# A change to a kernel

A Trainium2 kernel in raw Bass. Each change is traced through the code before it is run; then its result is given, and at the end why.

## The inputs

The reference program's inputs, by name, type and shape:

~~~text
x: float32 [32, 128, 256]
ctx_1024: float32 [32, 128, 256]
L0_attn_Wq: float32 [256, 256]
L0_attn_bq: float32 [256]
L0_attn_Wk: float32 [256, 256]
L0_attn_bk: float32 [256]
L0_attn_Wv: float32 [256, 256]
L0_attn_bv: float32 [256]
L0_attn_Wo: float32 [256, 256]
L0_attn_bo: float32 [256]
L0_xattn_Wq: float32 [256, 256]
L0_xattn_bq: float32 [256]
L0_xattn_Wk: float32 [256, 256]
L0_xattn_bk: float32 [256]
L0_xattn_Wv: float32 [256, 256]
L0_xattn_bv: float32 [256]
L0_xattn_Wo: float32 [256, 256]
L0_xattn_bo: float32 [256]
L0_ffn_router_w: float32 [8, 256]
L0_ffn_expert_weights: float32 [8, 256, 256]
~~~

## The kernel

This version passes the check below. Parts that the changes do not touch are left out, as marked.

~~~python
from contextlib import ExitStack
import concourse.bass as bass
from concourse import mybir
F32 = mybir.dt.float32
F32R = mybir.dt.float32r
ACT = mybir.ActivationFunctionType
ALU = mybir.AluOpType
AX = mybir.AxisListType
P = 128
EPS = 1e-5
TOP_EPS = 1e-6
WINDOW = 128
MASKED = 1e30
# ... lines 14 to 30 stand in the diff
    BATCHES, TOK, D = x.shape
    EX = router.shape[0]
    HEADS = 16
    HD = D // HEADS
    C = D // P
    NG = BATCHES // PAIR
    PLACES = 4
    ROWS = PLACES * HD
    UNITS = HEADS // 2
    FUNITS = PAIR * EX // 2
    TOK2 = PAIR * TOK
# ... lines 42 to 46 left out
    def active(i, stage):
        return not isinstance(i, int) or 0 <= i - stage < NG
    STAGE_OF = {n: stage for n, stage, _ in BANK_USERS}
    BANK_OF = {n: k for n, _, k in BANK_USERS}
    def nth(i, name):
        return i - STAGE_OF[name] + 1
    def bank_of(name):
        return BANK_OF[name]
    def freed(i, name):
        g = i - STAGE_OF[name]
        unit = int(name[1:]) if name[1:].isdigit() else 0
        if name in emptied:
            return emptied[name], g + 1
        if name == "attended":
            return o2_divided, g + 1
        if name == "logits":
# ... lines 63 to 69 left out
        return (first_summed, second_scaled)[unit % 2], EX * g + 2 * (unit // 2 + 1)
    def freed_before(i, name):
        at = [n for n, _, _ in BANK_USERS].index(name)
        if not isinstance(i, int):
            back = next(k for k in range(1, len(BANK_USERS) + 1) if BANK_USERS[at - k][2] == BANK_OF[name])
            return freed(i if back <= at else i - 1, BANK_USERS[at - back][0])
        before = [(k, p) for k in range(i + 1) for p, (_, stage, to) in enumerate(BANK_USERS)
                  if (k, p) < (i, at) and to == BANK_OF[name] and active(k, stage)]
        return freed(before[-1][0], BANK_USERS[before[-1][1]][0]) if before else (r_exped, 0)
    def wait(eng, sem, value):
        if not isinstance(value, int) or value > 0:
            eng.wait_ge(sem, value)
    def wait_alone(eng, sem, value):
        if not isinstance(value, int) or value > 0:
# ... lines 84 to 86 left out
    with stack:
# ... lines 88 to 93 left out
        names = ["q1", "k1", "v1", "o1", "q2", "k2", "v2", "o2"]
        w_dram = dict(zip(names, [wq1, wk1, wv1, wo1, wq2, wk2, wv2, wo2]))
        w_scale = {n: {"q1": SCALE1, "k1": SCALE1, "q2": SCALE2, "k2": -1.0}.get(n, 1.0) for n in names}
        W = {n: sb(f"w_{n}", [P, 2, C, D], F32R) for n in names[:7]}
        W["o2"] = sb("w_o2", [P, 2, PAIR, C, D], F32R)
        WE = sb("w_experts", [P, 2, C, EX * D], F32R)
        router_t = sb("router_t", [P, 2, C, EX], F32R)
        b_dram = {"q1": bq1, "k1": bk1, "q2": bq2, "k2": bk2}
# ... lines 102 to 105 left out
        R_AT = {"v1": 0, "o1": 1, "v2": 2, "o2": 3}
# ... lines 107 to 109 left out
        falling = sb("falling", [P, PAIR, EX])
# ... lines 111 to 121 left out
        v1 = sb("v1", [P, PAIR, D])
        v2_flat = sb("v2", [P, PAIR * HEADS * 2 * HD])
        v2_by_head = v2_flat[:].rearrange("p (b e k) -> p b e k", b=PAIR, e=HEADS)
        o1 = sb("o1", [P, PAIR, D])
        o2 = sb("o2", [P, PAIR, D])
# ... lines 127 to 148 left out
        r_exp = sb("r_exp", [P, PAIR, EX])
        r_sum = sb("r_sum", [P, PAIR])
        r_rsum = sb("r_rsum", [P, PAIR])
        r_p = sb("r_p", [P, PAIR, EX])
        r_rest = sb("r_rest", [P, PAIR, EX])
        r_eq = sb("r_eq", [P, PAIR, EX])
        r_key = sb("r_key", [P, PAIR, EX])
        r_first = sb("r_first", [P, PAIR])
        r_hot = [sb(f"r_hot{j}", [P, PAIR, EX]) for j in range(2)]
# ... lines 158 to 162 left out
        r_wh = [r_eq, sb("r_wh1", [P, PAIR, EX])]
        r_c = sb("r_c", [P, PAIR, EX])
# ... lines 165 to 168 left out
        w_raw.update({"k2": x1[:], "v2": x1_o2[:]})
        o2_raw = [h[2][:], x2[:]]
        router_raw = o1[0:EX, 0, :]
# ... lines 172 to 181 left out
        attended = bank[:, BANK_OF["attended"], :]
        logits = bank[:, BANK_OF["logits"], 0:PAIR * EX].rearrange("p (b e) -> p b e", b=PAIR)
        router_ps = small[:, 128:128 + C * EX].rearrange("p (c e) -> p c e", c=C)
# ... lines 185 to 193 left out
        turned_names = ["turn_ctx", "turn_h1", "turn_o1", "turn_h2", "turn_h3"]
        filled = {n: sem(f"filled_{n}") for n in turned_names + ["turn_r"] + names}
        rounded = {n: sem(f"rounded_{n}") for n in turned_names + list(b_dram)}
        emptied = {n: sem(f"emptied_{n}") for n in turned_names + names}
# ... lines 198 to 212 left out
        emptied["turn_r"] = r_turned
        o2_high, o2_split = sem("o2_high"), sem("o2_split")
        logits_ready, r_maxed, r_exped = sem("logits_ready"), sem("r_maxed"), sem("r_exped")
        r_step, r_tail, routed, bias_routed = sem("r_step"), sem("r_tail"), sem("routed"), sem("bias_routed")
        expert_ready, base_ready, first_summed, second_scaled, second_summed = (
            sem("expert_ready"), sem("base_ready"), sem("first_summed"), sem("second_scaled"), sem("second_summed"))
        passed = {e: sem(f"passed_{n}") for n, e in (("sp", nc.sync.engine), ("pool", nc.gpsimd.engine), ("dve", nc.vector.engine))}
        block = stack.enter_context(nc.Block())
        def e_half(part, k):
            return WE[:, part, k // 2, k % 2 * EX * D // 2:(k % 2 + 1) * EX * D // 2]
# ... lines 223 to 231 left out
        def w_source(n):
            if n == "o2":
# ... lines 234 to 237 left out
        def w_out(n, part):
            if n == "o2":
# ... lines 240 to 253 left out
        def _(sp):
            with nc.allow_non_contiguous_dma("biases by channel, once"):
# ... lines 256 to 262 left out
                for n, b in (("v1", bv1), ("o1", bo1), ("v2", bv2), ("o2", bo2)):
# ... lines 264 to 272 left out
            for k in range(2 * C):
                c, some = k // 2, slice(k % 2 * EX // 2, (k % 2 + 1) * EX // 2)
# ... lines 275 to 282 left out
            def lay_heads(i, g, n, split, target, freed, count=UNITS):
                wait_alone(sp, rounded[n], nth(i, n))
# ... lines 285 to 288 left out
                wait_alone(sp, emptied[n], nth(i, n))
# ... lines 290 to 292 left out
            def iteration(i):
                gp, gs, gc, gr, ge = i - PROJECT, i - SELF, i - CROSS, i - ROUTE, i - EXPERTS
                def lay_k2():
                    if active(i, CROSS):
                        lay_heads(i, gc, "k2", k_split, ks2, cross_scored)
                def lay_q2():
                    if active(i, CROSS):
                        lay_heads(i, gc, "q2", q_split, qs2, cross_scored)
                def lay_k1():
                    if active(i, PROJECT):
                        lay_heads(i, gp, "k1", k_split, ks1_in, k1_laid, 1)
                def lay_q1():
                    if active(i, PROJECT):
                        lay_heads(i, gp, "q1", q_split, qs1, self_scored)
                def load_context():
                    if active(i, SELF):
                        if active(i, CROSS):
                            wait_alone(sp, filled["turn_ctx"], nth(i, "turn_ctx"))
# ... lines 311 to 316 left out
                def spread_w():
                    if active(i, SELF):
# ... lines 319 to 325 left out
                def store():
                    if active(i, EXPERTS):
                        wait_alone(sp, first_summed, EX * (ge + 1))
                        wait_alone(sp, second_summed, EX * (ge + 1))
                        sp.dma_start(out_g[ge], y).then_inc(stored, 16)
# ... lines 331 to 346 left out
        def _(pool):
# ... lines 348 to 357 left out
            for e in range(EX):
                nc.gpsimd.memset(falling[:, :, e:e + 1], float(EX - e)).then_inc(falling_ready, 1)
            nc.gpsimd.memset(minus_half[:], -0.5).then_inc(falling_ready, 1)
            pool.wait_ge(falling_ready, EX + 1)
# ... lines 362 to 375 left out
            def iteration(i):
                gp, gs, gc, gr, ge = i - PROJECT, i - SELF, i - CROSS, i - ROUTE, i - EXPERTS
                def deviation3():
                    if active(i, ROUTE):
# ... lines 380 to 383 left out
                def deviation2():
                    if active(i, SELF):
                        invert_deviation(1, gs)
                def residual2():
                    if active(i, CROSS):
                        pool.wait_ge(x1_ready, gc + 1)
                        wait(pool, x2_ready, gc)
                        add_bias(x1_o2, x1, "o2").then_inc(x1_o2_ready, 1)
                def residual1():
                    if active(i, PROJECT):
                        if isinstance(i, int) and i == PROJECT:
                            pool.wait_ge(bias_in, 4 * 16)
                        pool.wait_ge(x_loaded, 16 * (gp + 1))
                        wait(pool, x1_ready, gp)
                        add_bias(x_o1, x_in, "o1").then_inc(x_o1_ready, 1)
                def sum_second():
                    if not active(i, EXPERTS):
                        return
                    pool.wait_ge(base_ready, ge + 1)
                    for e in range(EX):
                        pool.wait_ge(second_scaled, EX * ge + e + 1)
                        if e:
                            pool.wait_ge(second_summed, EX * ge + e)
                        nc.gpsimd.tensor_tensor(y[:, 1, :], y[:, 1, :], scaled[:, e % 4, :], ALU.add)\
                            .then_inc(second_summed, 1)
                def clear_v2():
                    if isinstance(i, int) and i == PROJECT:
                        pool.wait_ge(w_low, 8 + 2 * C)
                        nc.gpsimd.memset(v2_flat[:], 0.0).then_inc(zeros_ready, 1)
                def clear_operands():
                    if isinstance(i, int) and i == PROJECT:
                        for s in (ks1_in[:].bitcast(F32), qs1[:].bitcast(F32), qs2[:].bitcast(F32), ks2[:].bitcast(F32), rsum1[:]):
                            nc.gpsimd.memset(s, 0.0).then_inc(zeros_ready, 1)
                def normalize1():
                    if active(i, PROJECT):
                        if active(i, CROSS):
                            wait_alone(pool, filled["turn_h2"], nth(i, "turn_h2"))
                        elif active(i - 1, PROJECT):
                            wait_alone(pool, filled["turn_h1"], nth(i - 1, "turn_h1"))
                        normalize(0, gp, x_in)
                def normalize2():
                    if active(i, SELF):
                        if active(i, PROJECT):
                            wait_alone(pool, filled["turn_h1"], nth(i, "turn_h1"))
                        elif active(i, CROSS):
                            wait_alone(pool, filled["turn_h2"], nth(i, "turn_h2"))
                        normalize(1, gs, x1)
                def normalize3():
                    if active(i, ROUTE):
                        normalize(2, gr, x2)
                def lay_k1():
                    if active(i, PROJECT):
                        wait_alone(pool, laid["k1"], MOVES * 16 * (gp + 1))
# ... lines 437 to 439 left out
                def route_weights():
                    if active(i, ROUTE):
# ... lines 442 to 444 left out
                def route_spread():
                    if active(i, ROUTE):
                        pool.wait_ge(r_tail, 4 * gr + 1)
                        nc.gpsimd.tensor_tensor(r_pw[:], r_top[:], r_w[:], ALU.mult).then_inc(r_tail, 1)
                        for j in range(2):
                            nc.gpsimd.tensor_tensor(r_wh[j][:], r_hot[j][:], r_w[:, :, j:j + 1].to_broadcast([P, PAIR, EX]), ALU.mult)\
                                .then_inc(r_tail, 1)
                def route_sum():
                    if active(i, ROUTE):
                        wait_alone(pool, first_summed, EX * gr)
                        wait_alone(pool, second_scaled, EX * gr)
                        pool.wait_ge(r_tail, 4 * gr + 4)
                        nc.gpsimd.tensor_tensor(r_c[:], r_wh[0][:], r_wh[1][:], ALU.add).then_inc(routed, 1)
                        nc.gpsimd.tensor_tensor(r_bias[:], r_pw[:, :, 0], r_pw[:, :, 1], ALU.add).then_inc(bias_routed, 1)
                def base():
                    if active(i, ROUTE):
# ... lines 461 to 464 left out
                        last.then_inc(base_ready, 1)
                def weigh_v():
                    if active(i, SELF):
                        pool.wait_ge(w_spread, 4 * 16 * (gs + 1))
                        if active(i - 1, SELF) and not (isinstance(i, int) and gs == 0):
                            pool.wait_ge(filled["turn_o1"], nth(i - 1, "turn_o1"))
                        nc.gpsimd.tensor_tensor(
                            o1[:].rearrange("p b (g x) -> p (b g) x", x=HD),
                            v1[:].rearrange("p b (g x) -> p (b g) x", x=HD),
# ... lines 474 to 494 left out
        def _(act):
# ... lines 496 to 502 left out
            def high(i, name, target):
                act.wait_ge(filled[name], nth(i, name))
                nc.scalar.activation(target[:, 0].rearrange("p c t -> p (c t)"), bank[:, bank_of(name), :], ACT.Copy)\
                    .then_inc(rounded[name], 1)
            def high_biased(i, name, target):
                if isinstance(i, int) and i == PROJECT:
                    act.wait_ge(bcol_ready, 4)
                act.wait_ge(filled[name], nth(i, name))
# ... lines 511 to 527 left out
            def iteration(i):
                gp, gs, gc, gr, ge = i - PROJECT, i - SELF, i - CROSS, i - ROUTE, i - EXPERTS
                def split_later():
                    if isinstance(i, int) and i == PROJECT:
# ... lines 532 to 536 left out
                def self_exps(u):
                    if active(i, SELF):
                        if isinstance(i, int) and i == SELF and u == 0:
                            act.wait_ge(w_low, 8)
                        wait(act, self_weighed, slot_freed(gs, u))
# ... lines 542 to 544 left out
                def cross_exps(u):
                    if active(i, CROSS):
                        if isinstance(i, int) and i == CROSS and u == 0:
                            act.wait_ge(w_low, 8 + 2 * C)
                        wait(act, cross_turned, slot_freed(gc, u))
                        exps(cross_maxed, cross_exped, gc, u, nmax2, e2, sum2_place, -1.0,
                             bank[:, bank_of(f"c{u}"), :])
                def spread_r():
                    if active(i, CROSS):
                        act.wait_ge(cross_inverted, gc + 1)
                        wait(act, o2_split, gc)
                        nc.scalar.activation(o2[:].rearrange("p b (g x) -> p (b g) x", x=HD),
                                             rsum2[:].rearrange("p b g -> p (b g)").unsqueeze(2)
                                             .to_broadcast([P, PAIR * HEADS, HD]), ACT.Copy).then_inc(r_spread, 1)
                def copy_r():
                    if active(i, CROSS):
                        act.wait_ge(filled["turn_r"], nth(i, "turn_r"))
                        nc.scalar.activation(o2[:].rearrange("p b n -> p (b n)"), bank[:, bank_of("turn_r"), :], ACT.Copy)\
                            .then_inc(r_turned, 1)
                def copy_turned(u):
                    if active(i, CROSS):
                        act.wait_ge(cross_turned, UNITS * gc + u + 1)
                        wait(act, cross_attended, UNITS * gc + u - 1)
# ... lines 568 to 580 stand in the diff
                def router_exps():
                    if active(i, ROUTE):
                        act.wait_ge(r_maxed, gr + 1)
                        for b in range(PAIR):
                            last = nc.scalar.activation(r_exp[:, b, :], logits[:, b, :], ACT.Exp, bias=r_nmax[:, b:b + 1],
                                                        accum_out=r_sum[:, b:b + 1])
                        last.then_inc(r_exped, 1)
                def high_o2():
                    if active(i, ROUTE):
                        act.wait_ge(o2_divided, gr + 1)
                        if active(i - 1, SELF):
                            act.wait_ge(filled["o1"], nth(i - 1, "o1"))
                        nc.scalar.activation(turned_o[:, 0].rearrange("p c t -> p (c t)"),
                                             o2[:].rearrange("p b n -> p (b n)"), ACT.Copy).then_inc(o2_high, 1)
                def high_ctx():
                    if active(i, CROSS):
                        high(i, "turn_ctx", turned_in)
                def high_h2():
                    if active(i, CROSS):
                        high(i, "turn_h2", turned_h)
                def high_k2():
                    if active(i, CROSS):
                        wait(act, laid["k1"], MOVES * 16 * (min(i, NG) if isinstance(i, int) else i))
                        high_biased(i, "k2", k_split)
                def high_q2():
                    if active(i, CROSS):
                        wait(act, laid["q1"], MOVES * 16 * (min(i, NG) if isinstance(i, int) else i))
                        high_biased(i, "q2", q_split)
                def high_h3():
                    if active(i, ROUTE):
                        wait(act, expert_ready, FUNITS * gr)
                        high(i, "turn_h3", turned_h3)
                def high_h1():
                    if active(i, PROJECT):
                        high(i, "turn_h1", turned_in)
                def high_q1():
                    if active(i, PROJECT):
                        if active(i, CROSS):
                            act.wait_ge(laid["q2"], MOVES * 16 * (gc + 1))
                        else:
                            wait(act, laid["q1"], MOVES * 16 * gp)
                        high_biased(i, "q1", q_split)
                def high_k1():
                    if active(i, PROJECT):
                        if active(i, CROSS):
                            act.wait_ge(laid["k2"], MOVES * 16 * (gc + 1))
                        else:
                            wait(act, laid["k1"], MOVES * 16 * gp)
                        high_biased(i, "k1", k_split)
                def high_o1():
# ... lines 631 to 643 stand in the diff
                self_exps(3)
                self_exps(4)
                self_exps(5)
                high_h3()
                high_h1()
                scale_second(3)
                self_exps(6)
                router_exps()
                self_exps(7)
                high_k1()
                high_q1()
                split_later()
                cross_exps(0)
                cross_exps(1)
                copy_turned(0)
                cross_exps(2)
                cross_exps(3)
                copy_turned(2)
                cross_exps(4)
                high_o1()
                cross_exps(5)
                copy_turned(4)
                cross_exps(6)
                cross_exps(7)
# ... lines 668 to 673 stand in the diff
            def split_low(some):
                for n in some:
                    dve.wait_ge(w_high, names.index(n) + 1)
                    for to, source, high_part in zip(w_out(n, 1), w_source(n), w_out(n, 0)):
                        last = nc.vector.scalar_tensor_tensor(out=to, in0=source, scalar=w_scale[n], in1=high_part,
                                                              op0=ALU.mult, op1=ALU.subtract)
                    last.then_inc(w_low, 1)
            def low(i, name, target):
                dve.wait_ge(rounded[name], nth(i, name))
                nc.vector.tensor_tensor(target[:, 1].rearrange("p c t -> p (c t)"), bank[:, bank_of(name), :],
                                        target[:, 0].rearrange("p c t -> p (c t)"), ALU.subtract)\
                    .then_inc(emptied[name], 1)
            def low_biased(i, name, target):
                dve.wait_ge(rounded[name], nth(i, name))
# ... lines 688 to 691 left out
                last.then_inc(emptied[name], 1)
# ... lines 693 to 708 left out
            def with_bias(i, name, to, done):
                dve.wait_ge(filled[name], nth(i, name))
                wait(dve, *done)
                nc.vector.tensor_tensor(to[:], in_bank(name),
                                        brow[:, R_AT[name], :].unsqueeze(1).to_broadcast([P, PAIR, D]), ALU.add)\
                    .then_inc(emptied[name], 1)
            def iteration(i):
                gp, gs, gc, gr, ge = i - PROJECT, i - SELF, i - CROSS, i - ROUTE, i - EXPERTS
                def split_first():
                    if isinstance(i, int) and i == PROJECT:
                        split_low(names[:FIRST_WEIGHTS])
                def split_later():
                    if isinstance(i, int) and i == PROJECT:
# ... lines 722 to 727 left out
                        dve.wait_ge(falling_ready, EX)
# ... lines 729 to 733 left out
                def self_max(u):
                    if active(i, SELF):
                        maxima(self_scored, self_maxed, gs, u, nmax1, bank[:, bank_of(f"s{u}"), :])
                def self_invert(u):
                    if active(i, SELF):
# ... lines 739 to 742 left out
                    if active(i, CROSS):
                        wait_alone(dve, cross_scored, UNITS * gc + u + 1)
                        for s in range(4):
                            block = bank[:, bank_of(f"c{u}"), s * P:(s + 1) * P]
                            last = nc.vector.tensor_tensor_reduce(block, block, mask[:], 1.0, MASKED, ALU.add, ALU.min,
                                                                  nmax2[:, u, s:s + 1])
                        last.then_inc(cross_maxed, 1)
                def copy_turned(u):
                    if active(i, CROSS):
                        dve.wait_ge(cross_turned, UNITS * gc + u + 1)
                        wait(dve, cross_attended, UNITS * gc + u - 1)
# ... lines 754 to 767 stand in the diff
                STEPS = 15
                def stepped(n):
                    dve.wait_ge(r_step, STEPS * gr + n)
                def wide(a, n):
                    return a.unsqueeze(2).to_broadcast([P, PAIR, n])
                def router_max():
                    if active(i, ROUTE):
                        dve.wait_ge(logits_ready, gr + 1)
                        nc.vector.tensor_reduce(r_nmax[:], logits, AX.X, ALU.max, negate=True).then_inc(r_maxed, 1)
                def route_total():
                    if active(i, ROUTE):
                        dve.wait_ge(r_exped, gr + 1)
                        nc.vector.reciprocal(r_rsum[:], r_sum[:]).then_inc(r_step, 1)
                def route_share():
                    if active(i, ROUTE):
                        stepped(1)
                        nc.vector.tensor_tensor(r_p[:], r_exp[:], wide(r_rsum[:], EX), ALU.mult).then_inc(r_step, 1)
                def route_top(j):
                    if active(i, ROUTE):
                        stepped(2 + 6 * j)
                        if j == 0:
                            wait(dve, routed, gr)
                        nc.vector.tensor_reduce(r_top[:, :, j], (r_p, r_rest)[j][:], AX.X, ALU.max).then_inc(r_step, 1)
                def route_equal(j):
                    if active(i, ROUTE):
                        stepped(3 + 6 * j)
                        nc.vector.tensor_tensor(r_eq[:], (r_p, r_rest)[j][:], wide(r_top[:, :, j], EX), ALU.is_equal)\
                            .then_inc(r_step, 1)
                def route_key(j):
                    if active(i, ROUTE):
                        stepped(4 + 6 * j)
                        nc.vector.tensor_tensor(r_key[:], r_eq[:], falling[:], ALU.mult).then_inc(r_step, 1)
                def route_place(j):
                    if active(i, ROUTE):
                        stepped(5 + 6 * j)
                        nc.vector.tensor_reduce(r_first[:], r_key[:], AX.X, ALU.max).then_inc(r_step, 1)
                def route_hot(j):
                    if active(i, ROUTE):
                        stepped(6 + 6 * j)
                        nc.vector.tensor_tensor(r_hot[j][:], falling[:], wide(r_first[:], EX), ALU.is_equal).then_inc(r_step, 1)
                def route_rest():
                    if active(i, ROUTE):
# ... lines 810 to 812 left out
                def route_norm():
                    if active(i, ROUTE):
# ... lines 815 to 817 left out
                def route_invert():
                    if active(i, ROUTE):
                        stepped(14)
                        nc.vector.reciprocal(r_rnorm[:], r_norm[:]).then_inc(r_step, 1)
                def low_o2():
                    if active(i, ROUTE):
                        dve.wait_ge(o2_high, gr + 1)
                        nc.vector.tensor_tensor(turned_o[:, 1].rearrange("p c t -> p (c t)"),
                                                o2[:].rearrange("p b n -> p (b n)"),
                                                turned_o[:, 0].rearrange("p c t -> p (c t)"), ALU.subtract)\
                            .then_inc(o2_split, 1)
                def low_ctx():
                    if active(i, CROSS):
                        low(i, "turn_ctx", turned_in)
                def low_h2():
                    if active(i, CROSS):
                        low(i, "turn_h2", turned_h)
                def add_x2():
                    if active(i, ROUTE):
                        dve.wait_ge(filled["o2"], nth(i, "o2"))
                        dve.wait_ge(x1_o2_ready, gr + 1)
                        wait(dve, base_ready, gr)
                        nc.vector.tensor_tensor(x2[:], in_bank("o2"), x1_o2[:], ALU.add).then_inc(emptied["o2"], 1)
                def statistics_x2():
                    if active(i, ROUTE):
                        dve.wait_ge(emptied["o2"], nth(i, "o2"))
                        statistics(2, x2, x2_ready)
                def aggregate_x2():
                    if active(i, ROUTE):
                        aggregate(2, gr, x2_ready)
                def low_k2():
                    if active(i, CROSS):
                        low_biased(i, "k2", k_split)
                def low_q2():
                    if active(i, CROSS):
                        low_biased(i, "q2", q_split)
                def add_v2():
                    if active(i, CROSS):
                        if isinstance(i, int) and i == CROSS:
                            dve.wait_ge(zeros_ready, 6)
                        dve.wait_ge(filled["v2"], nth(i, "v2"))
                        wait(dve, cross_attended, UNITS * gc)
                        for b in range(PAIR):
                            at = b * HEADS * 2 * HD
                            last = nc.vector.tensor_tensor(
                                v2_flat[:, at:at + HEADS * 2 * HD].rearrange("p (m k x) -> p m k x", k=4, x=HD)[:, :, 0:4:3],
                                in_bank("v2")[:, b].rearrange("p (m k x) -> p m k x", k=2, x=HD),
                                brow[:, R_AT["v2"], :].rearrange("p (m k x) -> p m k x", k=2, x=HD), ALU.add)
                        last.then_inc(emptied["v2"], 1)
                def low_h3():
                    if active(i, ROUTE):
                        low(i, "turn_h3", turned_h3)
# ... lines 870 to 876 left out
                def scale_biases():
                    if isinstance(i, int) and i == PROJECT:
# ... lines 879 to 883 left out
                def copy_w_row():
                    if active(i, SELF):
                        dve.wait_ge(self_weighed, UNITS * (gs + 1))
                        wait(dve, w_spread, 4 * 16 * gs)
                        nc.vector.tensor_copy(w_row[:], w_sum.rearrange("p (g t) -> p t g", t=8)).then_inc(w_laid, 1)
                def low_h1():
                    if active(i, PROJECT):
                        low(i, "turn_h1", turned_in)
                def low_q1():
                    if active(i, PROJECT):
                        low_biased(i, "q1", q_split)
                def low_k1():
                    if active(i, PROJECT):
                        low_biased(i, "k1", k_split)
                def low_o1():
                    if active(i, SELF):
                        low(i, "turn_o1", turned_o)
                def add_v1():
                    if active(i, PROJECT):
                        if isinstance(i, int) and i == PROJECT:
                            dve.wait_ge(bias_in, 4 * 16)
                        with_bias(i, "v1", v1, (o1_ready, gp))
                def add_x1():
                    if active(i, SELF):
                        dve.wait_ge(filled["o1"], nth(i, "o1"))
                        dve.wait_ge(x_o1_ready, gs + 1)
                        wait(dve, x1_o2_ready, gs)
                        wait(dve, ln_done[1], gs)
                        nc.vector.tensor_tensor(x1[:], in_bank("o1"), x_o1[:], ALU.add).then_inc(emptied["o1"], 1)
                def statistics_x1():
                    if active(i, SELF):
                        dve.wait_ge(emptied["o1"], nth(i, "o1"))
                        statistics(1, x1, x1_ready)
                def aggregate_x1():
                    if active(i, SELF):
                        aggregate(1, gs, x1_ready)
                def invert_r():
                    if active(i, CROSS):
                        dve.wait_ge(cross_exped, UNITS * (gc + 1))
                        wait(dve, r_spread, gc)
                        nc.vector.reciprocal(rsum2[:], sum2[:]).then_inc(cross_inverted, 1)
                def divide_o2():
                    if active(i, CROSS):
                        wait_alone(dve, cross_attended, UNITS * (gc + 1))
# ... lines 928 to 941 stand in the diff
                aggregate1()
                statistics_x2()
                aggregate_x2()
                sum_first(2)
                low_k2()
                self_invert(1)
                self_max(3)
                low_q2()
                self_invert(2)
                self_max(4)
                self_max(5)
                sum_first(3)
# ... lines 954 to 991 left out
                copy_turned(5)
                add_x1()
                statistics_x1()
                invert_r()
                aggregate_x1()
                route_key(1)
                route_place(1)
                copy_turned(7)
                route_hot(1)
                route_norm()
# ... lines 1002 to 1007 stand in the diff
            pe.wait_ge(ident_ready, 1)
            PRODUCTS = ((0, 0), (0, 1), (1, 0))
            def turn(i, name, source):
                wait(pe, *freed_before(i, name))
                for c in range(C):
                    for b in range(PAIR):
                        last = nc.tensor.transpose(bank[:, bank_of(name), (c * PAIR + b) * P:(c * PAIR + b + 1) * P],
                                                   source[:, b, c * P:(c + 1) * P], ident[:])
                last.then_inc(filled[name], 1)
            def project_turned(i, name, weights, turned, m):
                if m == 0:
                    wait(pe, *freed_before(i, name))
# ... lines 1020 to 1026 left out
            def project(i, name, weights, turned, b):
                if b == 0:
                    wait(pe, *freed_before(i, name))
# ... lines 1030 to 1037 left out
            def iteration(i):
                gp, gs, gc, gr, ge = i - PROJECT, i - SELF, i - CROSS, i - ROUTE, i - EXPERTS
                def turn_router():
                    if isinstance(i, int) and i == PROJECT:
                        pe.wait_ge(router_in, 16)
                        for c in range(C):
                            last = nc.tensor.transpose(router_ps[:, c, :], router_raw[:, c * P:(c + 1) * P],
                                                       ident[0:EX, 0:EX])
                        last.then_inc(router_turned, 1)
                def self_scores(u):
                    if not active(i, SELF):
                        return
                    if u == 0:
                        pe.wait_ge(laid["q1"], MOVES * 16 * (gs + 1))
                        pe.wait_ge(k1_laid, gs + 1)
                    wait(pe, *freed_before(i, f"s{u}"))
# ... lines 1054 to 1059 left out
                def self_weights(u):
                    if not active(i, SELF):
                        return
                    if isinstance(i, int) and i == SELF and u == 0:
# ... lines 1064 to 1066 left out
                    if u == 0:
                        wait(pe, w_laid, gs)
# ... lines 1069 to 1075 left out
                def cross_scores(u):
                    if not active(i, CROSS):
                        return
                    if u == 0:
                        pe.wait_ge(laid["q2"], MOVES * 16 * (gc + 1))
                        pe.wait_ge(laid["k2"], MOVES * 16 * (gc + 1))
                    wait(pe, *freed_before(i, f"c{u}"))
# ... lines 1083 to 1087 left out
                def cross_turn(u):
# ... lines 1089 to 1091 left out
                    wait(pe, *freed_before(i, f"t{u}"))
# ... lines 1093 to 1097 left out
                def cross_attend(u):
                    if not active(i, CROSS):
                        return
                    if u == 0:
                        pe.wait_ge(emptied["v2"], nth(i, "v2"))
                        wait(pe, *freed_before(i, "attended"))
                    pe.wait_ge(*((e2_by_dve, UNITS // 2 * gc + u // 2 + 1) if u % 2 else
                                 (e2_by_act, UNITS // 2 * gc + u // 2 + 1)))
                    for hh in range(2):
                        for b in range(PAIR):
                            e = cross_head(u, hh)
                            tile, col = o2_slot(e, b) // 2 * 2 * HD, (e // 8 * PAIR + b) * P
                            last = nc.tensor.matmul(attended[tile:tile + 2 * HD, col:col + P], v2_by_head[:, b, e, :],
                                                    e2_t[:, u % 2, hh, b, :], start=(u % 2 == 0), stop=(u % 2 == 1))
                    last.then_inc(cross_attended, 1)
                def turn_r():
                    if active(i, CROSS):
                        pe.wait_ge(r_spread, gc + 1)
                        turn(i, "turn_r", o2)
                def route():
                    if not active(i, ROUTE):
                        return
                    pe.wait_ge(emptied["turn_h3"], nth(i, "turn_h3"))
                    wait(pe, *freed_before(i, "logits"))
                    for b in range(PAIR):
                        for k, (wp, xp) in enumerate(PRODUCTS):
                            for c in range(C):
                                last = nc.tensor.matmul(logits[:, b, :], turned_h3[:, xp, c, b * TOK:(b + 1) * TOK],
                                                        router_t[:, wp, c, :], start=(k == 0 and c == 0),
# ... lines 1127 to 1138 stand in the diff
                    terms = [(wp, xp, c) for wp, xp in PRODUCTS for c in range(C)]
                    for k in range(len(terms) // 2 * (h % 2), len(terms) // 2 * (h % 2 + 1)):
                        wp, xp, c = terms[k]
                        last = nc.tensor.matmul(bank[:, bank_of(f"f{f}"), :],
                                                turned_h3[:, xp, c, b * TOK:(b + 1) * TOK], WE[:, wp, c, col:col + 2 * D],
                                                start=(k == 0), stop=(k == len(terms) - 1))
                    if not first_half:
                        last.then_inc(expert_ready, 1)
                def turn_ctx():
                    if active(i, CROSS):
                        pe.wait_ge(c_loaded, 16 * (gc + 1))
                        turn(i, "turn_ctx", c_in)
                def turn_h2():
                    if active(i, CROSS):
                        pe.wait_ge(ln_done[1], gc + 1)
                        turn(i, "turn_h2", h[1])
                def turn_h3():
                    if active(i, ROUTE):
                        pe.wait_ge(ln_done[2], gr + 1)
                        turn(i, "turn_h3", h[2])
                def turn_h1():
                    if active(i, PROJECT):
                        pe.wait_ge(ln_done[0], gp + 1)
                        turn(i, "turn_h1", h[0])
                def turn_o1():
                    if active(i, SELF):
                        pe.wait_ge(o1_ready, gs + 1)
                        turn(i, "turn_o1", o1)
                def project_out2(part):
                    if active(i, ROUTE):
                        pe.wait_ge(o2_split, gr + 1)
                        project(i, "o2", W["o2"], turned_o, part)
                def project_k2(part):
                    if active(i, CROSS):
                        pe.wait_ge(emptied["turn_ctx"], nth(i, "turn_ctx"))
                        project_turned(i, "k2", W["k2"], turned_in, part)
                def project_v2(part):
                    if active(i, CROSS):
                        pe.wait_ge(emptied["turn_ctx"], nth(i, "turn_ctx"))
                        project(i, "v2", W["v2"], turned_in, part)
                def project_q2(part):
                    if active(i, CROSS):
                        pe.wait_ge(emptied["turn_h2"], nth(i, "turn_h2"))
                        project_turned(i, "q2", W["q2"], turned_h, part)
                def project_q1(part):
                    if active(i, PROJECT):
                        pe.wait_ge(emptied["turn_h1"], nth(i, "turn_h1"))
                        project_turned(i, "q1", W["q1"], turned_in, part)
                def project_k1(part):
                    if active(i, PROJECT):
                        if isinstance(i, int) and i == PROJECT and part == 0:
                            pe.wait_ge(w_low, FIRST_WEIGHTS)
                        pe.wait_ge(emptied["turn_h1"], nth(i, "turn_h1"))
                        project_turned(i, "k1", W["k1"], turned_in, part)
                def project_v1(part):
                    if active(i, PROJECT):
                        pe.wait_ge(emptied["turn_h1"], nth(i, "turn_h1"))
                        project(i, "v1", W["v1"], turned_in, part)
                def project_out1(part):
# ... lines 1198 to 1220 stand in the diff
                project_q2(0)
                project_q2(1)
                experts_half(10)
                self_scores(4)
                experts_half(11)
                self_weights(0)
                self_weights(1)
                self_weights(2)
                self_scores(5)
                experts_half(12)
                experts_half(13)
                project_v2(0)
                turn_h3()
                experts_half(14)
                project_v2(1)
                experts_half(15)
                turn_h1()
# ... lines 1238 to 1241 left out
                route()
                project_k1(0)
                cross_scores(0)
                project_k1(1)
                cross_scores(1)
                project_q1(0)
                project_q1(1)
                cross_scores(2)
                self_weights(5)
                self_weights(6)
                self_weights(7)
                turn_router()
                cross_turn(0)
                cross_scores(3)
                cross_scores(4)
                cross_turn(1)
                project_v1(0)
                cross_scores(5)
                cross_attend(0)
                cross_turn(2)
                project_v1(1)
                cross_attend(1)
                cross_scores(6)
                turn_o1()
                cross_turn(3)
                cross_attend(2)
                cross_scores(7)
                cross_turn(4)
                cross_attend(3)
                project_out1(0)
                cross_turn(5)
                project_out1(1)
                cross_turn(6)
                cross_attend(4)
                cross_attend(5)
                cross_turn(7)
# ... lines 1278 to 1283 stand in the diff
    + ["L0_ffn_router_w", "L0_ffn_expert_weights"]
def kernel(**inputs):
    import numpy as _np
    import concourse.bacc as _bacc
    from concourse import mybir as _mybir
    from concourse.bass_utils import run_bass_kernel_spmd as _run
    nc = _bacc.Bacc("TRN2", target_bir_lowering=False, num_devices=1)
    arrays, args = {}, []
    for name in _INS:
        a = _np.ascontiguousarray(inputs[name])
        arrays[f"in_{name}"] = a
# ... lines 1295 to 1300 left out
~~~

## The check

Each version is built for the chip and then run in the instruction-level simulator with its race detector on. The run must end, and the outputs must be finite and agree with the reference within bounds. A version can fail by a data race, a semaphore race, a deadlock, NaN or inf, wrong values, a read of memory that it has not written, or a refusal by the build. The simulator fills memory that was never written with NaN and refuses most reads of bytes that still belong to an earlier tile. The race detector takes semaphore waits and drains, with what follows from them, as order. Queue order serves between TensorE's matmuls and transposes, except in the row-tile case below; on another engine it does not order a compute instruction's write after an earlier compute instruction's read, whatever the distance. It also counts as data races, when nothing orders them, two engines on one PSUM bank and 32-partition quadrant, reads included; two matmuls from different row tiles of one tiling mode into one bank and quadrant; and two Pool instructions in which different Q7 cores both read or both write the same 16 partitions, the cores being counted from each operand's start partition. A wait on an engine's compute instruction covers its earlier compute instructions. Most reads of SBUF or PSUM bytes last written under another tensor's name are refused, padding included.

## Change 1, to the kernel above

~~~diff
--- before.py
+++ after.py
@@ -14,17 +14,18 @@
 PAIR = 2
 PROJECT, SELF, CROSS, ROUTE, EXPERTS = range(5)
 STAGES = 5
+EARLY_UNITS, EARLY_SUMS = 4, 2
 BANK_USERS = [
-    ("f0", EXPERTS, 4), ("f1", EXPERTS, 5), ("turn_ctx", CROSS, 6), ("s0", SELF, 3), ("f2", EXPERTS, 1),
-    ("s1", SELF, 2), ("f3", EXPERTS, 0), ("turn_h2", CROSS, 5), ("s2", SELF, 4), ("k2", CROSS, 6),
-    ("o2", ROUTE, 3), ("f4", EXPERTS, 2), ("s3", SELF, 1), ("q2", CROSS, 3), ("f5", EXPERTS, 5),
-    ("s4", SELF, 2), ("s5", SELF, 3), ("f6", EXPERTS, 0), ("v2", CROSS, 4), ("turn_h3", ROUTE, 1),
-    ("f7", EXPERTS, 6), ("turn_h1", PROJECT, 0), ("s6", SELF, 4), ("s7", SELF, 5), ("logits", ROUTE, 3),
-    ("k1", PROJECT, 6), ("c0", CROSS, 1), ("c1", CROSS, 2), ("q1", PROJECT, 0), ("c2", CROSS, 4),
-    ("t0", CROSS, 1), ("c3", CROSS, 3), ("c4", CROSS, 5), ("t1", CROSS, 6), ("v1", PROJECT, 2),
-    ("c5", CROSS, 0), ("attended", CROSS, 1), ("t2", CROSS, 4), ("c6", CROSS, 3), ("turn_o1", SELF, 6),
-    ("t3", CROSS, 2), ("c7", CROSS, 5), ("t4", CROSS, 4), ("o1", SELF, 6), ("t5", CROSS, 4), ("t6", CROSS, 2),
-    ("t7", CROSS, 3), ("turn_r", CROSS, 6),
+    ("turn_ctx", CROSS, 2), ("s0", SELF, 3), ("s1", SELF, 4), ("turn_h2", CROSS, 0), ("s2", SELF, 3),
+    ("k2", CROSS, 2), ("o2", ROUTE, 1), ("f4", EXPERTS, 5), ("s3", SELF, 4), ("q2", CROSS, 0),
+    ("f5", EXPERTS, 6), ("s4", SELF, 3), ("s5", SELF, 4), ("f6", EXPERTS, 5), ("v2", CROSS, 1),
+    ("turn_h3", ROUTE, 2), ("f7", EXPERTS, 6), ("turn_h1", PROJECT, 0), ("s6", SELF, 3), ("s7", SELF, 4),
+    ("logits", ROUTE, 6), ("k1", PROJECT, 1), ("c0", CROSS, 3), ("c1", CROSS, 4), ("q1", PROJECT, 2),
+    ("c2", CROSS, 3), ("t0", CROSS, 5), ("c3", CROSS, 4), ("c4", CROSS, 3), ("t1", CROSS, 5),
+    ("v1", PROJECT, 0), ("c5", CROSS, 4), ("attended", CROSS, 6), ("t2", CROSS, 5), ("c6", CROSS, 3),
+    ("turn_o1", SELF, 2), ("t3", CROSS, 5), ("c7", CROSS, 4), ("t4", CROSS, 5), ("o1", SELF, 0),
+    ("t5", CROSS, 5), ("t6", CROSS, 5), ("t7", CROSS, 5), ("turn_r", CROSS, 1), ("f0", ROUTE, 5),
+    ("f1", ROUTE, 6), ("f2", ROUTE, 5), ("f3", ROUTE, 6),
 ]
 def decoder_layer(nc, x, ctx, wq1, bq1, wk1, bk1, wv1, bv1, wo1, bo1,
                   wq2, bq2, wk2, bk2, wv2, bv2, wo2, bo2, router, experts, out):
@@ -568,13 +569,15 @@
                         nc.scalar.activation(e2_t[:, 0].rearrange("p h b a -> p (h b a)"), bank[:, bank_of(f"t{u}"), :], ACT.Copy)\
                             .then_inc(e2_by_act, 1)
                 def scale_second(q):
-                    if not active(i, EXPERTS):
+                    stage = ROUTE if q < EARLY_SUMS else EXPERTS
+                    if not active(i, stage):
                         return
-                    act.wait_ge(expert_ready, FUNITS * ge + 2 * q + 2)
+                    g = i - stage
+                    act.wait_ge(expert_ready, FUNITS * g + 2 * q + 2)
                     if q == 0:
-                        act.wait_ge(routed, ge + 1)
+                        act.wait_ge(routed, g + 1)
                     for e in (2 * q, 2 * q + 1):
-                        wait(act, second_summed, EX * ge + max(e - 3, 0))
+                        wait(act, second_summed, EX * g + max(e - 3, 0))
                         nc.scalar.activation(scaled[:, e % 4, :], bank[:, bank_of(f"f{2 * q + 1}"), (e % 2) * D:(e % 2 + 1) * D],
                                              ACT.Copy,
                                              scale=r_c[:, 1, e:e + 1]).then_inc(second_scaled, 1)
@@ -631,13 +634,11 @@
                     if active(i, SELF):
                         high(i, "turn_o1", turned_o)
                 high_ctx()
-                scale_second(0)
                 high_o2()
                 self_exps(0)
                 high_h2()
                 self_exps(1)
                 high_k2()
-                scale_second(1)
                 self_exps(2)
                 high_q2()
                 scale_second(2)
@@ -668,6 +669,8 @@
                 copy_turned(6)
                 spread_r()
                 copy_r()
+                scale_second(0)
+                scale_second(1)
             pipeline(act, iteration)
         @block.vector
         def _(dve):
@@ -754,14 +757,16 @@
                         nc.vector.tensor_copy(e2_t[:, 1].rearrange("p h b a -> p (h b a)"), bank[:, bank_of(f"t{u}"), :])\
                             .then_inc(e2_by_dve, 1)
                 def sum_first(q):
-                    if not active(i, EXPERTS):
+                    stage = ROUTE if q < EARLY_SUMS else EXPERTS
+                    if not active(i, stage):
                         return
-                    dve.wait_ge(expert_ready, FUNITS * ge + 2 * q + 1)
+                    g = i - stage
+                    dve.wait_ge(expert_ready, FUNITS * g + 2 * q + 1)
                     for e in (2 * q, 2 * q + 1):
                         if e == 0:
-                            dve.wait_ge(base_ready, ge + 1)
+                            dve.wait_ge(base_ready, g + 1)
                         else:
-                            dve.wait_ge(first_summed, EX * ge + e)
+                            dve.wait_ge(first_summed, EX * g + e)
                         nc.vector.scalar_tensor_tensor(
                             out=y[:, 0, :], in0=bank[:, bank_of(f"f{2 * q}"), (e % 2) * D:(e % 2 + 1) * D], scalar=r_c[:, 0, e:e + 1],
                             in1=y[:, 0, :], op0=ALU.mult, op1=ALU.add).then_inc(first_summed, 1)
@@ -928,14 +933,12 @@
                         dve.wait_ge(r_turned, gc + 1)
                         nc.vector.tensor_tensor(o2[:].rearrange("p b n -> p (b n)"), attended,
                                                 o2[:].rearrange("p b n -> p (b n)"), ALU.mult).then_inc(o2_divided, 1)
-                sum_first(0)
                 self_max(0)
                 low_ctx()
                 self_max(1)
                 low_o2()
                 statistics1()
                 low_h2()
-                sum_first(1)
                 self_max(2)
                 self_invert(0)
                 add_x2()
@@ -1002,6 +1005,8 @@
                 route_invert()
                 split_later()
                 divide_o2()
+                sum_first(0)
+                sum_first(1)
             pipeline(dve, iteration)
         @block.tensor
         def _(pe):
@@ -1127,12 +1132,14 @@
                                                         stop=(k == 2 and c == C - 1))
                     last.then_inc(logits_ready, 1)
                 def experts_half(h):
-                    if not active(i, EXPERTS):
+                    f = h // 2
+                    if not active(i, STAGE_OF[f"f{f}"]):
                         return
-                    f = h // 2
                     first_half = h % 2 == 0
                     if first_half:
-                        if isinstance(i, int) and i == EXPERTS and f == 0:
+                        if f == 0:
+                            pe.wait_ge(emptied["turn_h3"], nth(i, "f0"))
+                        if isinstance(i, int) and i == STAGE_OF["f0"] and f == 0:
                             pe.wait_ge(w_low, 8 + 2 * C)
                         wait(pe, *freed_before(i, f"f{f}"))
                     b, col = f % PAIR, (f // PAIR) * 2 * D
@@ -1198,23 +1205,15 @@
                     if active(i, SELF):
                         pe.wait_ge(emptied["turn_o1"], nth(i, "turn_o1"))
                         project(i, "o1", W["o1"], turned_o, part)
-                experts_half(0)
-                experts_half(1)
-                experts_half(2)
                 turn_ctx()
-                experts_half(3)
                 self_scores(0)
-                experts_half(4)
                 self_scores(1)
-                experts_half(5)
-                experts_half(6)
                 turn_h2()
                 self_scores(2)
                 project_k2(0)
                 project_k2(1)
                 project_out2(0)
                 project_out2(1)
-                experts_half(7)
                 experts_half(8)
                 self_scores(3)
                 experts_half(9)
@@ -1278,6 +1277,14 @@
                 cross_attend(6)
                 turn_r()
                 cross_attend(7)
+                experts_half(0)
+                experts_half(1)
+                experts_half(2)
+                experts_half(3)
+                experts_half(4)
+                experts_half(5)
+                experts_half(6)
+                experts_half(7)
             pipeline(pe, iteration)
 _INS = ["x", "ctx_1024"] + [f"L0_{a}_{w}" for a in ("attn", "xattn")
                             for w in ("Wq", "bq", "Wk", "bk", "Wv", "bv", "Wo", "bo")] \
~~~

### Trace

1. The hunks, in order.
- `BANK_USERS`: f0 to f3 become ROUTE users at the end of the order, and every user gets a new bank in 0..6. `EARLY_UNITS, EARLY_SUMS = 4, 2` is new, and `EARLY_UNITS` has no printed use.
- ACT `scale_second`: stage ROUTE for q<2, touching `scaled`, `r_c`, `second_scaled`.
- ACT order: `scale_second(0)` and `(1)` move behind `copy_r()`.
- DVE `sum_first`: the same stage rule, touching `y[:,0]`, `first_summed`.
- DVE order: `sum_first(0)` and `(1)` move behind `divide_o2()`.
- PE `experts_half`: stage from `STAGE_OF`, a new wait on `emptied["turn_h3"]` at f0, and the `w_low` wait at i=3.
- PE order: halves 0..7 move behind `cross_attend(7)`.

2. Does the list order match PE issue order, as `freed_before` needs? PE issues turn_ctx, s0, s1, turn_h2, s2, k2, o2, f4, s3, q2, f5, s4, s5, f6, v2, turn_h3, f7, turn_h1. Lines 1238 to 1241 are left out (s6 and s7 belong there). Then come logits, k1, c0, c1, q1, c2, t0, c3, c4, t1, v1, c5, attended, t2, c6, turn_o1, t3, c7, t4, o1, t5, t6, t7, turn_r, f0..f3. This is the list.

3. Can a split user be interrupted in its own bank? v2(0)/v2(1) is in bank 1 with turn_h3 (2) and f7 (6) between. f4 in 5 has s3 (4) between; f5 in 6 has s4 (3). v1 in 0 has c5, attended and t2 in 4, 6, 5. o1 in 0 has t5 in 5. attended in 6 has no other bank 6 user until f1. No interruption.

4. Unit counts. The eight f units give FUNITS=8, EX=8. `expert_ready` for g=0 reaches 4 at the end of i=3, 8 within i=4, 12 at the end of i=4. `sum_first(0)` waits 8g+1, `scale_second(1)` 8g+4, `sum_first(2)` at i=g+4 waits 8g+5. All agree. `freed` for f3 gives `second_scaled` 8g+4 with g=i-1-3 when f5 asks in the next iteration, and f2 gives `first_summed` 8g+4 for f4. Both are met by the tail calls.

5. Dynamic edge: first users per bank look back to iteration i-1, at o1, turn_r, turn_o1, c6, c7, f2, f3. At i=4 all of these were active at 3 (f2 and f3 with g=0). In the drain, at i=NG+2, f1's previous user is logits, since CROSS is inactive; the static search picks `(r_exped, g+1)`. Good.

6. Is `turned_h3` overwritten too early? `high_h3` waits `expert_ready, FUNITS * gr`, which is f7 of gr-1. f0..f3 of gr read after `emptied["turn_h3"]` reaches gr+1, and the next `high_h3` waits for all eight units. Closed.

7. Is `r_c` ready and kept? `route_sum` waits `first_summed` and `second_scaled` at EX*gr, both reached within iteration i by q=2,3, then increments `routed`. The ACT tail waits `routed, g + 1`. DVE waits `base_ready, g+1`; lines 461 to 464 of base are left out, so whether it waits for `routed` itself is unseen, but it had to order `r_c` for DVE already, since `sum_first` never had another wait for it. The sums of g run before the next `route_sum`, which waits EX*(g+1). Closed on the printed waits.

8. `scaled` slots: e=0..3 wait `second_summed, EX*g + 0`, so the four slots were drained for g-1, and ACT needs no Pool sum of g inside iteration i. e=4 waits 8g+1, produced by `sum_second` in i+1. No cycle.

9. `y`: the store of g-1 sits in iteration i, as base(g) does. The tail sums wait for base(g). Nothing printed in Pool or SP for iteration i waits on iteration i+1, so the earlier consumer adds no cycle.

10. Tail: f0 (bank 5) waits for t7's copy, which DVE makes before `divide_o2`. f1 (bank 6) waits `o2_divided, gc+1`, so `attended` is read before it is overwritten. f2 waits `sum_first(0)`, f3 waits `scale_second(0)`; each waits only for f0 or f1. DVE reaches `divide_o2` after `cross_attend(7)` and `copy_r`, both ahead of the tail. Closed.

11. Early bank waits. s2 waits exps(0), behind high_ctx and high_o2 on ACT, both ready. s3 needs exps(1). s4 needs exps(2), behind high_k2; k2 is already issued. s5 needs exps(3), behind `scale_second(2)`, which needs Pool to have begun `sum_second`. In the passing code turn_h3 waited for s3 behind the same call, so nothing before `sum_second` on Pool can need turn_h3 or later. Nothing in Pool's iteration before `sum_second` waits on that iteration's s5, f6 or v2. Closed.

12. c0 waits exps(6) and c1 exps(7), while weights 5 to 7 come after c2. `self_exps` waits `slot_freed(gs, u)`, whose body is left out: two slots would stall c1, and s4 as well; three or more would not. The printed lines show no such stall.

13. turn_o1 (bank 2) waits low_q1. The old table made c5 wait for it, which is earlier on PE, so its DVE place is safe. o1 (bank 0) waits add_v1. The old t3 in bank 2 waited for v1, also earlier. k1 (bank 1) waits add_v2, as old s6 did. turn_h3 waits low_k2, printed ahead of the middle of the DVE order.

14. All t units share bank 5. t1 needs ACT copy 0. t2 needs DVE copy 1, before v1(1); if add_v1 stood before copy 1 on DVE a cycle would form, but lines 954 to 991 are left out. Copy 1 needs only t1, before v1(0). t3 needs ACT copy 2 (attended +1, met by attend 0). t4 needs copy 3 (+2, met by attend 1). t5 needs copy 4 (+3, attend 2). t6 needs copy 5 (+4, attend 3). t7 needs copy 6 (+5, attend 4). f0 needs copy 7 (+6, attend 5). c6 waits exps(4), behind copy 2, and t2 is issued. c7 waits exps(5), behind high_o1, and turn_o1 is issued. Closed.

15. PSUM sharing. The Trainium skill (PSUM) says two engines may not touch one bank and quadrant at once, and each change of user is guarded by the reader's semaphore. Its `first_mm` rule clears a bank's bits; with no interleaving by step 3 no open sum is lost. Startup: ACT has waited `w_low, 8 + 2 * C` at i=CROSS, PE waits it at i=3.

16. Weighing. No fault follows from the printed lines. The riskiest access is f1 over `attended` in bank 6, closed by `return o2_divided, g + 1`. What stays open is the unseen slot count and the DVE place of copy 1, either of which would show as a deadlock. The forecast is a pass.

Verdict before the run: it passes the check (chance of passing: 80 in 100).

### Result

The version passed the check.

## Why change 1 passed

A near version deadlocked:

~~~text
DeadlockException: Deadlock detected!
simulate(): machine quiescent with 32 timeline(s) still parked — deadlock:
  core 0 I-1534: parked on SemWait { wait: SyncWait { sync_type: semaphore, id: 188, ant_name: Some("cross_turned"), wait_mode: sem_ge_imm, wait_value: Some(11), wait_reg: None }, receive_overhead_ns: 4 }
  core 0 I-265: parked on SemWait { wait: SyncWait { sync_type: semaphore, id: 181, ant_name: Some("x_o1_ready"), wait_mode: sem_ge_imm, wait_value: Some(4), wait_reg: None }, receive_overhead_ns: 0 }
[cut]
~~~

From that version to this one (the hunks that bear on the fault; 6 others are left out):

~~~diff
--- before.py
+++ after.py
@@ -22,9 +22,9 @@
     ("turn_h3", ROUTE, 2), ("f7", EXPERTS, 6), ("turn_h1", PROJECT, 0), ("s6", SELF, 3), ("s7", SELF, 4),
     ("logits", ROUTE, 6), ("k1", PROJECT, 1), ("c0", CROSS, 3), ("c1", CROSS, 4), ("q1", PROJECT, 2),
-    ("c2", CROSS, 3), ("t0", CROSS, 5), ("c3", CROSS, 4), ("f0", ROUTE, 5), ("c4", CROSS, 3), ("t1", CROSS, 5),
-    ("f1", ROUTE, 6), ("v1", PROJECT, 0), ("c5", CROSS, 4), ("attended", CROSS, 6), ("t2", CROSS, 5),
-    ("c6", CROSS, 3), ("f2", ROUTE, 5), ("turn_o1", SELF, 2), ("t3", CROSS, 5), ("c7", CROSS, 4),
-    ("t4", CROSS, 5), ("f3", ROUTE, 6), ("o1", SELF, 0), ("t5", CROSS, 5), ("t6", CROSS, 5), ("t7", CROSS, 5),
-    ("turn_r", CROSS, 1),
+    ("c2", CROSS, 3), ("t0", CROSS, 5), ("c3", CROSS, 4), ("c4", CROSS, 3), ("t1", CROSS, 5),
+    ("v1", PROJECT, 0), ("c5", CROSS, 4), ("attended", CROSS, 6), ("t2", CROSS, 5), ("c6", CROSS, 3),
+    ("turn_o1", SELF, 2), ("t3", CROSS, 5), ("c7", CROSS, 4), ("t4", CROSS, 5), ("o1", SELF, 0),
+    ("t5", CROSS, 5), ("t6", CROSS, 5), ("t7", CROSS, 5), ("turn_r", CROSS, 1), ("f0", ROUTE, 5),
+    ("f1", ROUTE, 6), ("f2", ROUTE, 5), ("f3", ROUTE, 6),
 ]
 def decoder_layer(nc, x, ctx, wq1, bq1, wk1, bk1, wv1, bv1, wo1, bo1,
@@ -1253,10 +1253,6 @@
                 cross_turn(0)
                 cross_scores(3)
-                experts_half(0)
-                experts_half(1)
                 cross_scores(4)
                 cross_turn(1)
-                experts_half(2)
-                experts_half(3)
                 project_v1(0)
                 cross_scores(5)
@@ -1266,6 +1262,4 @@
                 cross_attend(1)
                 cross_scores(6)
-                experts_half(4)
-                experts_half(5)
                 turn_o1()
                 cross_turn(3)
@@ -1286,4 +1278,12 @@
                 turn_r()
                 cross_attend(7)
+                experts_half(0)
+                experts_half(1)
+                experts_half(2)
+                experts_half(3)
+                experts_half(4)
+                experts_half(5)
+                experts_half(6)
+                experts_half(7)
             pipeline(pe, iteration)
 _INS = ["x", "ctx_1024"] + [f"L0_{a}_{w}" for a in ("attn", "xattn")
~~~

The riskiest point is who uses banks 5 and 6 between f0 to f3 and their readers. `sum_first(0)` stands on DVE behind `divide_o2()`, which waits `wait_alone(dve, cross_attended, UNITS * (gc + 1))`. `scale_second(0)` stands on ACT behind every `copy_turned` and `copy_r()`. So nothing that those calls need may wait for the bank of one of f0 to f3 in the same iteration.

The near version put f0 between c3 and t1, both f0 and t1 in bank 5. At i=3 (g=0, gc=1) `cross_turn(1)` then waits through `freed_before` for `first_summed` 2. DVE reaches that sum only after `cross_attended` 16, and the later attends sit behind t1 on PE. ACT, past `copy_turned(0)`, parks in `copy_turned(2)` at `UNITS * gc + u + 1` = 8+2+1 = 11, the message's `cross_turned` value. `x_o1_ready` 4 is likely a consequence. The one printed wait on it, in `add_x1`, asks for `gs + 1` = 3 at i=3, so the line that asks for 4 is not printed. A second cycle stood behind the first: attended followed f1 in bank 6 and needed `scale_second(0)`; not run on its own.

Here f0 to f3 stand at the end of the list, after `("turn_r", CROSS, 1)`, and `experts_half(0)` follows `cross_attend(7)`. The eight turns and attends no longer depend on the tail sums. f0 waits for t7's copy, f1 for `o2_divided`, f2 and f3 for the first tail calls. The rule comes from the code's in-order programs and waits.

On a chip. No chip run of this version is shown, and a pass in the simulator leaves that open.

The trace in hindsight. The forecast was right. Steps 10 and 14 decided it: each of t1 to t7 in bank 5 waits for a copy whose inputs PE has already issued, and f0 to f3 wait only for readers that PE has already fed. Step 2's match of list and issue order supports both. At least two statements are false, though neither of these changes the verdict. Step 1 says that every user gets a new bank, but s0 (3), f7 (6), turn_h1 (0) and c6 (3) keep theirs. Step 10 says that the first tail calls wait only for f0 or f1, but `sum_first(0)` also waits for `base_ready`, and `scale_second(0)` for `routed` and `second_summed`, which steps 7 and 8 treat. The pass settles, for the simulator, the doubts left on unprinted lines: `slot_freed` in step 12, the DVE place of `copy_turned(1)` in step 14, the body of `base()` in step 7, and the place of s6 and s7 in step 2.

To carry over. When accumulator banks are reassigned and their readers moved to the end of an engine's program, check for every later user of the bank that its wait does not need a reader queued behind work which that same user must feed.
